# A change to a kernel

A Trainium2 kernel in raw Bass. Each change is traced through the code before it is run; then its result is given, and at the end why.

## The inputs

From the reference program:

~~~python
kernel_name = 'mk_macaron_d2_jaxref_r8_e0b0c8'
~~~

The reference program's inputs, by name, type and shape:

~~~text
L0_attn_x: float32 [4, 512, 128]
L0_attn_wq: float32 [128, 128]
L0_attn_wk: float32 [128, 128]
L0_attn_wv: float32 [128, 128]
L0_attn_out_w: float32 [128, 128]
L0_attn_out_b: float32 [128]
L0_ffn_q_node_w: float32 [15, 128]
L0_ffn_q_node_b: float32 [15]
L0_ffn_q_w1: float32 [16, 128, 64]
L0_ffn_q_b1: float32 [16, 64]
L0_ffn_q_w2: float32 [16, 64, 128]
L0_ffn_q_b2: float32 [16, 128]
L0_ffn_k_node_w: float32 [15, 128]
L0_ffn_k_node_b: float32 [15]
L0_ffn_k_w1: float32 [16, 128, 64]
L0_ffn_k_b1: float32 [16, 64]
L0_ffn_k_w2: float32 [16, 64, 128]
L0_ffn_k_b2: float32 [16, 128]
L0_ffn_v_node_w: float32 [15, 128]
L0_ffn_v_node_b: float32 [15]
L0_ffn_v_w1: float32 [16, 128, 64]
L0_ffn_v_b1: float32 [16, 64]
L0_ffn_v_w2: float32 [16, 64, 128]
L0_ffn_v_b2: float32 [16, 128]
L1_attn_norm_w: float32 [128]
L1_attn_W_in: float32 [128, 512]
L1_attn_conv_w: float32 [256, 4]
L1_attn_conv_b: float32 [256]
L1_attn_W_x: float32 [256, 96]
L1_attn_W_dt: float32 [64, 256]
L1_attn_b_dt: float32 [256]
L1_attn_A_log: float32 [256, 16]
L1_attn_D: float32 [256]
L1_attn_W_out: float32 [256, 128]
L1_ffn_gate_w: float32 [8, 128]
L1_ffn_gate_bias: float32 [8]
L1_ffn_w1: float32 [8, 256, 128]
L1_ffn_w2: float32 [8, 128, 256]
L1_ffn_w3: float32 [8, 256, 128]
L1_ffn_sw1: float32 [256, 128]
L1_ffn_sw2: float32 [128, 256]
L1_ffn_sw3: float32 [256, 128]
~~~

## The kernel

This version passes the check below. Parts that the changes do not touch are left out, as marked.

~~~python
from contextlib import ExitStack
import numpy as np
import concourse.bass as bass
from concourse import mybir
F32 = mybir.dt.float32
F32R = mybir.dt.float32r
BF16 = mybir.dt.bfloat16
ALU = mybir.AluOpType
ACT = mybir.ActivationFunctionType
AX_X = mybir.AxisListType.X
P = 128
T = 512
NT = T // P
BATCHES = 4
PAIRS = BATCHES // 2
LEAVES, LEAF_W, TREES = 16, 64, 3
# ... lines 17 to 21 left out
HEADS, DH, SLOTS = 16, 8, 6
NSTATE, NHALF = 16, 2
C_RING, C_LOADS = 3, 8
EPS = 1e-5
LEAF_SCALE = float(np.float32(1.0) / np.sqrt(P).astype(np.float32))
HALF_ROOT = float(np.sqrt(np.float32(0.5)))
HEAD_SCALE = float(1.0 / np.sqrt(np.float32(DH)))
# ... lines 29 to 31 left out
UNITS_OF_EXPERTS = [u for u, (kind, _) in enumerate(UNITS) if kind == "moe"]
UNITS_OF_HEADS = [u for u, (kind, _) in enumerate(UNITS) if kind == "mha"]
# ... lines 34 to 36 left out
QUADS = HEADS // 4
SLOTS_4 = [(0, 0, 4)] + [(qt, h, n) for qt, n in ((1, 2), (2, 1), (3, 1)) for h in range(0, 4, n)]
NS1 = len(SLOTS_4)
STEPS_4 = 2 * NT
NS2 = QUADS * STEPS_4
def heads_plan():
# ... lines 43 to 47 left out
    plan = {step: [] for step in range(-1, 2 * NS2 + 1)}
# ... lines 49 to 51 left out
    for step in range(2 * NS2):
# ... lines 53 to 65 left out
        if step == NS2 + 7:
            plan[step].append(("ctr", 0, 0))
        if step == NS2 + 9:
            plan[step].append(("out", 0, 0))
    plan[2 * NS2] = [("rows", 1, QUADS - 1), ("ctr", 1, 0), ("out", 1, 0)]
# ... lines 71 to 79 left out
POOL_STAGES = {0: "guess", 8: "exp 0", 9: "exp 1", 10: "exp 2", 11: "exp 3"}
# ... lines 81 to 85 left out
HEAD_DVE_STAGES = {0: "stats", 2: "rows", 6: "low", 7: "first", 9: "second", 10: "third", 11: "fourth", 12: "k first",
                   14: "k second", 15: "k rest", 16: "k last"}
# ... lines 88 to 92 left out
SPLIT_AT = {(0, i): n for n, i in enumerate(range(8, 24, 2))}
SPLIT_AT.update({(1, i): 8 + n for n, i in enumerate((10, 12, 14))})
SMALL_AT = 8
MOE_LAG = 2
ATTEND_AT = {0: [("values", 0)], 1: [("score", 2), ("turn", 1)], 3: [("turn", 2), ("score", 3)],
# ... lines 98 to 101 left out
HEAD_RESIDUALS = ["third", "fourth", "k rest", "k last"]
HEAD_LAG = {0: -6, 1: 11}
KEYS_LATER = 2
def stage_at(table, i, kind, host):
# ... lines 106 to 115 left out
    if kind == "mamba":
        table = {n: name for n, name in table.items() if name in ("stats", "guess", "rows", "turn", "high", "low")}
    return table.get(i)
MAX_ROW = SLOTS * DH
class Signal:
    def __init__(self, sem, kind, per, step=1):
        self.sem, self.kind, self.per, self.step = sem, kind, per, step
        self.made = 0
    def by(self, instruction):
        self.made += 1
        instruction.then_inc(self.sem, self.step)
    def at(self, k, i):
        assert 0 <= k * self.per + i < self.per * COUNT[self.kind]
        return (k * self.per + i + 1) * self.step
    def whole(self):
        assert self.made == self.per * COUNT[self.kind], (self.made, self.per, self.kind)
def program(nc, A, out):
    with ExitStack() as ctx:
        def sb(name, shape, dt=F32, stack=ctx):
            return stack.enter_context(nc.sbuf_tensor(name, shape, dt))
        def sem(name):
            return ctx.enter_context(nc.semaphore(name))
        bank = ctx.enter_context(nc.psum_tensor("bank", [P, 8, T], F32))
# ... lines 139 to 151 left out
        out_b = sb("out_b", [P, P])
        half = sb("half", [P, NT, EXPERTS])
        euler = sb("euler", [P, NT, EXPERTS])
        wx = sb("wx", [P, NHALF, 96])
        wdt = sb("wdt", [64, NHALF, P])
        wout = sb("wout", [P, NHALF, P])
        taps = sb("taps", [P, 4, P])
        col = sb("col", [P, 20])
        leaf_thr, node_b, norm_w = (col[:, i:i + 1] for i in range(3))
        conv_w = col[:, 5:13].rearrange("p (m c) -> p m c", m=NHALF)
        conv_b, b_dt, d_skip = col[:, 13:15], col[:, 15:17], col[:, 17:19]
        amat = sb("amat", [P, NHALF, NSTATE])
# ... lines 164 to 171 stand in the diff
        xT = [sb(f"xT_{s}", [P, 2, T], F32R) for s in "hl"]
        R = sb("R", [P, 2, TREES, T], BF16)
        xm = [R[:, p, 0:2, :].rearrange("p a t -> p (a t)").bitcast(F32).rearrange("p (t d) -> p t d", t=NT)
              for p in range(2)]
        comb = [R[0:EXPERTS, p, 0:2, :].rearrange("p a t -> p (a t)").bitcast(F32) for p in range(2)]
        cmp = [R[:, p, 1:3, :].rearrange("p a t -> p (a t)").bitcast(F32)
               .rearrange("p (c t a b) -> p c t a b", c=2, t=NT, a=EXPERTS) for p in range(2)]
        dbit = sb("dbit", [96, T], BF16)
        st = sb("st", [P, NT, 6])
        mv = sb("mv", [P, NT, 2])
        small = sb("small", [P, 13, NT])
        preload, gmax, gsum, grec, shift = (small[:, i, :] for i in (0, 9, 10, 11, 12))
# ... lines 184 to 232 left out
        a_v = sb("a_v", [P, NT, HEADS, 32], F32, s)
        a_p = sb("a_p", [P, 4, 2, T], F32, s)
# ... lines 235 to 245 left out
        a_vs = sb("a_vs", [P, NT, P], F32, s)
# ... lines 247 to 251 left out
        def q_of(h):
            return a_qs[h // 8][:, h % 8 // 2, :]
        def k_of(h):
            return a_ks[h // 8][:, h % 8, :]
# ... lines 256 to 281 left out
        def sig(name, kind, per, step=1):
            signals.append(Signal(sem(name), kind, per, step))
            return signals[-1]
# ... lines 285 to 355 left out
        a_vst = sig("a_vst", "mha", 1)
        a_vok = sig("a_vok", "mha", 2)
        a_fin = sig("a_fin", "mha", 1)
        a_wr = sig("a_wr", "mha", 12, 16)
        a_ldq = [sig(f"a_ldq_{n}", "mha", 1, 16) for n in range(2)]
        a_ldk = [sig(f"a_ldk_{n}", "mha", 2, 16) for n in range(2)]
        a_rld = sig("a_rld", "pair", 1, 16)
        a_s1 = sig("a_s1", "mha", QUADS * NS1)
        a_m1 = sig("a_m1", "mha", QUADS * NS1)
        a_mpt = sig("a_mpt", "mha", QUADS)
        a_mtr = sig("a_mtr", "mha", QUADS)
        a_mok = sig("a_mok", "mha", QUADS)
        a_mwr = sig("a_mwr", "mha", QUADS, 16)
# ... lines 369 to 374 stand in the diff
        a_norm = sig("a_norm", "mha", 4)
        a_ctr = sig("a_ctr", "mha", 1)
        a_cok = sig("a_cok", "mha", 1)
        a_out = sig("a_out", "mha", 1)
        n_in = sig("n_in", "mamba", 4)
        n_fill = sig("n_fill", "pair", 1)
        n_xps = sig("n_xps", "mamba", 2)
        n_cvs = sig("n_cvs", "mamba", 1)
        n_cvp = sig("n_cvp", "mamba", 1)
        n_sil = sig("n_sil", "mamba", 4)
        n_xdb = sig("n_xdb", "mamba", 1)
        n_dtc = sig("n_dtc", "mamba", 1)
# ... lines 387 to 433 left out
                eng.wait_ge(unit_done, done_before(u + 1))
        def batch_of(u):
            return 2 * (u // PER_PAIR) + UNITS[u][1]
        def smalls(eng):
            eng.wait_ge(small_in, 16 * NSMALL)
            eng.wait_ge(init_done, 1)
        def drive(i):
            return bank[:, (0, 1, 6)[i % 3], :]
        def other_projection(p, m):
            return bank[:, (4, 2)[p] + m, :]
        def gate_bank(p, m):
            return bank[:, (2 + m, (7, 6)[m])[p], :]
        def dtx_rows(c):
            return bank[:, 4 + c // 2, c % 2 * NHALF * P:(c % 2 + 1) * NHALF * P]
        def job_bank(i):
            return (4, 5, 2, 3)[i % 4] if i < RING_OF_4 else 4 + i % 2
        def flat(ap):
            return ap.rearrange("p a b -> p (a b)")
        block = ctx.enter_context(nc.Block())
        NSMALL, NEARLY = 10, 4
        @block.sync
        def _(sp):
            def load(dst, src, signal):
                return sp.dma_start(dst, src).then_inc(signal, 16)
            def batch(b):
                load(X[:, b], A["x"][b].rearrange("t p d -> p t d"), x_in[b])
            def tree_weights(t, which):
                load(stage_fw[:, t, which, :], A[("fw1", "fw2")[which]][:, t * M1 * P:(t + 1) * M1 * P],
                     fw_in[2 * t + which])
            def head_rows(k, side):
# ... lines 464 to 468 left out
                for slot, n, part in PART_RUNS:
                    for odd in range(2):
                        src = a_parts[64 * odd:64 * odd + 64]
                        src = src[:, part:part + 1].to_broadcast([64, n, T]) if side == 0 else src[:, 0:n]
                        dst = stack_dram[side, odd, DH * slot:DH * (slot + n)]
                        a_wr.by(sp.dma_start(dst.rearrange("(c d) h t -> (d h) c t", c=n), src))
            def half_queries(k, n):
                sp.wait_ge(a_wr.sem, a_wr.at(k, 5))
                pairs = slice(4 * n, 4 * n + 4)
                a_ldq[n].by(sp.dma_start(a_qs[n][:], stack_dram[0].rearrange("o r h t -> (o r) h t")[:, pairs]))
            def half_keys(k, n):
                sp.wait_ge(a_wr.sem, a_wr.at(k, 11))
                pairs = slice(4 * n, 4 * n + 4)
                for odd in range(2):
                    a_ldk[n].by(sp.dma_start(a_ks[n][64 * odd:64 * odd + 64, odd::2], stack_dram[1, odd][:, pairs]))
            def state_rows(k):
# ... lines 485 to 487 left out
                n_b0.by(sp.dma_start(n_brow, c_dram[0:1].to_broadcast([P, T])))
                for j in range(C_LOADS):
# ... lines 490 to 495 left out
                    n_cld[j % C_RING].by(sp.dma_start(n_cs[:, j % C_RING],
                                                      c_dram[NSTATE + 2 * j:NSTATE + 2 * j + 2].unsqueeze(0).to_broadcast([P, 2, T])))
            def combine_rows(k, p):
# ... lines 499 to 501 left out
                for n in range(EXPERTS // 2):
# ... lines 503 to 506 left out
                    m_cld[n].by(sp.dma_start(m_c[p][n],
                                             comb_dram[p, 2 * n:2 * n + 2].unsqueeze(0).to_broadcast([P, 2, T])))
            batch(0)
            for dst, name in ((col, "col"), (ident, "ident"), (tree, "tree")):
# ... lines 511 to 513 left out
            load(stage_b[:], A["bias"], bias_in)
# ... lines 515 to 520 left out
            small = [(t[:], name) for t, name in ((owT, "owT"), (wx, "wx"), (wdt, "wdt"), (wout, "wout"),
                                                  (amat, "a_log"), (gate_b, "gate_b"), (tri, "tri"),
                                                  (out_b, "out_b"), (cbf, "cbf"), (mw2, "mw2"))]
# ... lines 524 to 528 left out
            for side, name in enumerate(("q_rows", "k_rows")):
                for odd in range(2):
                    load(stack_dram[side, odd, MAX_ROW:], A[name][:, odd], rows_in)
            for n, what in enumerate(SPLITS):
# ... lines 533 to 536 left out
            for u, (kind, p) in enumerate(UNITS):
                k = kth[u]
                if kind == "mha":
# ... lines 540 to 543 left out
                    for quad in range(QUADS):
                        if p == 0 and quad == 3:
                            sp.wait_ge(a_s2.sem, a_s2.at(k, NS2 // 2 - 1))
# ... lines 547 to 559 left out
                        if p == 1 and quad == 0:
                            sp.wait_ge(a_s2.sem, a_s2.at(k - 1, NS2 - 1))
# ... lines 562 to 585 left out
        def _(pool):
            pool.memset(half[:], -0.5).then_inc(half_done, 1)
            pool.memset(euler[:], float(np.exp(np.float32(1.0)))).then_inc(init_done, 1)
            pool.wait_ge(half_done, 1)
            def expand(t):
                b_exp.by(nc.gpsimd.tensor_tensor(
                    b1w[:, t].rearrange("p (l h) -> p l h", l=LEAVES),
                    b1c[:, t:t + 1, :].to_broadcast([P, LEAVES, LEAF_W]),
                    block_of[:].unsqueeze(2).to_broadcast([P, LEAVES, LEAF_W]), ALU.mult))
# ... lines 595 to 597 left out
            def prologue(u, stage):
                if u == NU:
                    return
                kind, p = UNITS[u]
                k = kth[u]
                if stage == "guess":
                    pool.wait_ge(g_var.sem, g_var.at(u, 0))
                    w = norms(u)
                    g_rsq.by(nc.gpsimd.tensor_tensor(y0[:, 0:w], ve[:, 0:w], half[:, 0:w, 0:NT], ALU.pow))
                if stage in EXPS and kind == "moe" and UNITS[u - 1][0] == "moe":
                    t = EXPS.index(stage)
                    pool.wait_ge(e_sub.sem, e_sub.at(k, 0))
                    e_exp.by(nc.gpsimd.tensor_tensor(gexp[:, t], euler[:, t], glog[:, t], ALU.pow))
            def hand_over(u, i):
                if u + 1 < NU:
                    prologue(u + 1, stage_at(POOL_STAGES, i, UNITS[u + 1][0], UNITS[u][0]))
            def blank(pair, n):
                for odd in range(2):
# ... lines 616 to 621 stand in the diff
            for t in range(TREES):
                expand(t)
            pool.wait_ge(early_in, 16 * NEARLY)
            for c in range(4):
                tap(c)
            for u, (kind, p) in enumerate(UNITS):
                k = kth[u]
                if kind == "ffn":
                    prologue(u + 1, "guess")
                    if u + 1 < NU and UNITS[u + 1][0] == "mha":
                        if k == 1:
                            pool.wait_ge(w_lo.sem, w_lo.at(0, len(SPLITS) - 1))
                        pool.wait_ge(g_rsq.sem, g_rsq.at(u + 1, 0))
                        blank(kth[u + 1] // 2, 0)
                if kind == "moe":
                    for i in range(MSTEPS):
                        hand_over(u, i - MOE_LAG * p)
                if kind == "mha":
                    if p == 0:
# ... lines 641 to 654 stand in the diff
                    else:
                        pool.wait_ge(n_o.sem, n_o.at(k - 1, 0))
                    for i in range(2 * NSTATE):
                        pool.wait_ge(n_scan.sem, n_scan.at(k, i))
                        j = i // 4
                        if i % 4 == 0:
                            pool.wait_ge(n_cld[j % C_RING].sem, n_cld[j % C_RING].at(k, j // C_RING))
                        if i >= 4:
                            pool.wait_ge(n_ya.sem, n_ya.at(k, i - 4))
                        n_hcs.by(nc.gpsimd.tensor_tensor(n_hc[:, i % 4, :], n_h[:, i % 4, :],
                                                         n_cs[:, j % C_RING, i // 2 % 2, :], ALU.mult))
                        if i % 2 == 1:
# ... lines 667 to 669 left out
        def _(act):
# ... lines 671 to 675 left out
            def decay():
                act.activation(amat[:], amat[:], ACT.Exp).then_inc(amat_done, 1)
# ... lines 678 to 687 left out
            def prologue(u, stage):
                if u == NU:
                    return
                kind, p = UNITS[u]
                k = kth[u]
                if stage == "norm":
                    act.wait_ge(g_off.sem, g_off.at(kth[u - 1], 0))
                    for t in range(NT):
                        ins = act.activation(xm[p][:, t, :] if kind == "mamba" else xn[:, p, t, :], X[:, batch_of(u), t, :],
                                             ACT.Identity, bias=shift[:, t:t + 1],
                                             scale=rstd[:, norms(u) - 1, t:t + 1])
                    g_xn.by(ins)
                if stage == "high":
                    act.wait_ge(g_tr.sem, g_tr.at(u, 0))
                    g_xh.by(act.activation(xT[0][:, p, :], bank[:, 7, :], ACT.Copy,
                                           scale=norm_w if kind == "mamba" else 1.0))
                if stage == "exp 0" and kind == "moe" and UNITS[u - 1][0] != "moe":
                    act.wait_ge(e_sub.sem, e_sub.at(k, 0))
                    for t in range(NT):
                        e_exp.by(act.activation(gexp[:, t], glog[:, t], ACT.Exp))
                if stage in HEAD_PARTS and kind == "mha":
                    side, c = divmod(HEAD_PARTS.index(stage), 3)
                    if c == 0:
                        act.wait_ge(a_rotd.sem, a_rotd.at(k, side))
                    else:
                        act.wait_ge(a_res.sem, a_res.at(k, 2 * side + c - 1))
                    if side == 1 and c == 0:
                        act.wait_ge(a_wr.sem, a_wr.at(k, 5))
                    a_prt.by(act.activation(a_parts[:, c, :], a_rot(p)[0], ACT.Copy))
            def ffn(u, k):
                p = UNITS[u][1]
                for i in range(STEPS + 1):
# ... lines 720 to 724 left out
                    if after_heads(u) and i < 3:
                        job, _, n = HEADS_PLAN[2 * NS2][i]
# ... lines 727 to 760 left out
            def probs(k, qt):
                act.wait_ge(f_max.sem, f_max.at(k, qt))
                if qt >= 2:
                    act.wait_ge(f_ptr.sem, f_ptr.at(k, qt - 2))
                f_prob.by(act.activation(f_p[:, qt % 2, :], bank[:, 5, :], ACT.Exp, bias=f_s[:, 1, qt:qt + 1],
                                         scale=LEAF_SCALE, accum_out=f_s[:, 2, qt:qt + 1]))
            def copy_pT(k, qt):
                act.wait_ge(f_ptr.sem, f_ptr.at(k, qt))
                f_pok.by(act.activation(f_pT[:, :, qt * P:(qt + 1) * P],
# ... lines 770 to 780 left out
                    hand_over(u, i - MOE_LAG * p)
                act.wait_ge(m_s2.sem, m_s2.at(k, MSTEPS - 1))
                m_y.by(act.activation(m_yT[:], bank[:, 6, :], ACT.Copy))
            def mha(u, k):
                p = UNITS[u][1]
                if p == 0:
                    for job, x, n in HEADS_PLAN[-1]:
                        head_job(k, job, n)
                    hand_over(u, 5)
                for s_ in range(NS2):
                    at = NS2 * p + s_
                    w = T - s_ // 2 % NT * P
                    act.wait_ge(a_s2.sem, a_s2.at(k, s_))
                    if at >= 4:
                        act.wait_ge(a_pv.sem, a_pv.at(k - p, (at - 4) // 2))
                    b = 2 * (s_ % 2)
                    a_e2.by(act.activation(a_p[:, s_ % 4, :, 0:w], bank[:, b:b + 2, 0:w], ACT.Exp))
                    if at % 8 == 2 and at >= 8:
                        heads_out(k - p, at // 8 - 1)
                    for job, x, n in HEADS_PLAN[at]:
                        head_job(k - p + x, job, n)
                    if s_ >= HEAD_LAG[p] + 5 and s_ >= 1:
                        hand_over(u, s_ - HEAD_LAG[p])
                if p == 1:
                    heads_out(k - 1, 2 * QUADS - 1)
            def head_job(k, job, n):
                b = job_bank(HEADS_JOBS.index((job, k % 2, n)))
                if job == "turn":
                    act.wait_ge(a_mtr.sem, a_mtr.at(k, n))
                    if n >= 1 or k % 2 == 1:
                        act.wait_ge(a_mwr.sem, a_mwr.at(k, n - 1))
                    a_mok.by(act.activation(a_mT, bank[0:12, b, 0:T // 2].bitcast(BF16), ACT.Copy))
                if job == "vals":
                    act.wait_ge(a_vpr.sem, a_vpr.at(k, 0))
                    if k % 2 == 1:
                        act.wait_ge(a_vok.sem, a_vok.at(k - 1, 1))
                    a_vst.by(act.activation(flat(a_vs[:]), bank[:, b, :], ACT.Copy))
# ... lines 818 to 820 left out
            def heads_out(k, quad):
                act.wait_ge(a_pv.sem, a_pv.at(k, NT * quad + NT - 1))
# ... lines 823 to 827 left out
            def mamba(u, k):
# ... lines 829 to 841 left out
                n_sil.by(act.activation(n_xc[p][:, 1], bank[:, 5, :], ACT.Silu, bias=conv_b[:, 1:2]))
                if p == 1:
                    gate(1)
                act.activation(preload, half[:, 0, 0:NT], ACT.Exp)
                act.wait_ge(n_xdb.sem, n_xdb.at(k, 0))
                n_dtc.by(act.activation(n_dtr, bank[0:64, 4, :], ACT.Copy))
                for m in range(2):
                    act.wait_ge(n_dtp.sem, n_dtp.at(k, m))
                    n_abss.by(act.activation(n_abs[:, m, :], bank[:, m, :], ACT.Abs, bias=b_dt[:, m:m + 1]))
                act.wait_ge(n_abss.sem, n_abss.at(k, 1))
                n_us.by(act.activation(n_u, n_abs, ACT.Exp, scale=-1.0))
                act.wait_ge(n_us.sem, n_us.at(k, 0))
                for m in range(2):
                    n_lns.by(act.activation(n_ln[:, m], n_u[:, m], ACT.Ln, bias=1.0))
# ... lines 856 to 866 left out
            def decays(k, i):
                if i >= 4:
                    act.wait_ge(n_scan.sem, n_scan.at(k, i - 4))
                n_das.by(act.activation(n_da[:, i % 4, :], n_dt[:, i % 2, :], ACT.Exp,
# ... lines 871 to 877 left out
            def hand_over(u, i):
                if u + 1 < NU:
                    prologue(u + 1, stage_at(ACT_STAGES, i, UNITS[u + 1][0], UNITS[u][0]))
            for stage in ACT_STAGES.values():
                prologue(0, stage)
# ... lines 883 to 885 left out
            for u, (kind, p) in enumerate(UNITS):
# ... lines 887 to 889 left out
        def _(dve):
# ... lines 891 to 932 left out
            def prologue(u, stage):
# ... lines 934 to 962 left out
                if kind == "ffn":
                    if stage == "first":
                        dve.wait_ge(t_sc.sem, t_sc.at(k, 0))
                        t_bit.by(V.tensor_scalar(dbit[:], bank[0:96, 7, :], node_b[0:96], 0.0, ALU.add, ALU.is_ge))
                    if stage in ("second", "third", "fourth"):
                        t = ("second", "third", "fourth").index(stage)
                        dve.wait_ge(t_cnt.sem, t_cnt.at(k, t))
                        t_sel.by(V.tensor_scalar(R[:, p, t, :], bank[:, 7, :], leaf_thr, None, ALU.is_ge))
# ... lines 971 to 975 left out
                if kind == "moe":
# ... lines 977 to 981 left out
                    if stage == "fourth":
                        dve.wait_ge(e_exp.sem, e_exp.at(k, NT - 1))
                        scores(*router(u, p)[:4])
# ... lines 985 to 991 left out
            def per_token(v):
                return v.unsqueeze(2).to_broadcast([P, NT, EXPERTS])
# ... lines 994 to 1000 left out
            def scores(grec, gsc, gbi, gbo):
# ... lines 1002 to 1004 left out
                step(V.tensor_tensor(gbi, gsc, gate_b[:].unsqueeze(1).to_broadcast([P, NT, EXPERTS]), ALU.add))
                if gbo is not gbi:
                    step(V.tensor_copy(gbo, gbi))
            def ranks(gbi, gbo, more, same):
                full = [P, NT, EXPERTS, EXPERTS]
                other = gbo.unsqueeze(2).to_broadcast(full)
                own = gbi.unsqueeze(3).to_broadcast(full)
                V.tensor_tensor(more, other, own, ALU.is_gt)
                step(V.tensor_tensor(same, other, own, ALU.is_equal))
                step(V.tensor_tensor(same, same, tri[:].unsqueeze(1).to_broadcast(full), ALU.mult))
# ... lines 1015 to 1020 left out
            def ffn(u, k, p):
                for i in range(STEPS):
# ... lines 1023 to 1025 left out
                    if after_heads(u) and i < 3:
                        job, _, which = HEADS_PLAN[2 * NS2][i]
# ... lines 1028 to 1064 left out
            def weighted(k, b):
# ... lines 1066 to 1069 left out
                for qt in range(NT):
                    ins = V.scalar_tensor_tensor(X[:, b, qt, :], bank[:, 4, qt * P:(qt + 1) * P], f_s[:, 4, qt:qt + 1],
                                                 X[:, b, qt, :], ALU.mult, ALU.add)
                step(ins)
            def score_max(k, qt):
                dve.wait_ge(f_sco.sem, f_sco.at(k, qt))
                step(V.tensor_reduce(f_s[:, 0, qt:qt + 1], bank[:, 5, :], AX_X, ALU.max))
                f_max.by(V.tensor_scalar(f_s[:, 1, qt:qt + 1], f_s[:, 0, qt:qt + 1], -LEAF_SCALE, None, ALU.mult))
# ... lines 1078 to 1107 left out
            def mha(u, k, p):
                b = batch_of(u)
                if p == 0:
                    for n, (job, x, which) in enumerate(HEADS_PLAN[-1]):
# ... lines 1112 to 1117 left out
                V.tensor_tensor(X[:, b], X[:, b], out_b[:].unsqueeze(1).to_broadcast([P, NT, P]), ALU.add)
                for s_ in range(NS2):
                    for job, x, which in HEADS_PLAN[NS2 * p + s_]:
                        head_job(k - p + x, job, which, b - p + x)
                    if s_ >= HEAD_LAG[p] and s_ >= 1:
                        hand_over(u, s_ - HEAD_LAG[p])
            def normalise(k, g):
# ... lines 1125 to 1130 left out
                step(V.reciprocal(a_rec[:], src[:, :, :, DH]))
                a_norm.by(V.tensor_tensor(a_rows[:, :, 32 * g:32 * g + 32].rearrange("p t (c d) -> p t c d", d=DH),
                                          src[:, :, :, 0:DH], a_rec[:].unsqueeze(3).to_broadcast([P, NT, 4, DH]),
# ... lines 1134 to 1148 left out
            def head_job(k, job, n, batch):
# ... lines 1150 to 1155 left out
                if job == "slot":
                    quad, (qt, h0, nh) = n // NS1, SLOTS_4[n % NS1]
                    w = (qt + 1) * P
                    dve.wait_ge(a_s1.sem, a_s1.at(k, n))
                    src = bank[:, job_bank(HEADS_JOBS.index((job, k % 2, n))), 0:nh * w].rearrange("p (h w) -> p h w", w=w)
                    a_m1.by(V.tensor_reduce(a_mx[:, quad, qt, h0:h0 + nh], src, AX_X, ALU.max, negate=True))
# ... lines 1162 to 1248 left out
            def hand_over(u, i):
                if u + 1 < NU:
                    prologue(u + 1, stage_at(DVE_STAGES, i, UNITS[u + 1][0], UNITS[u][0]))
            for stage in DVE_STAGES.values():
                prologue(0, stage)
                first_splits(stage)
            for u, (kind, p) in enumerate(UNITS):
# ... lines 1256 to 1258 left out
        def _(pe):
            mm = nc.tensor.matmul
            pe.wait_ge(early_in, 16 * NEARLY)
            def product(dst, w, x, start=True, stop=True):
                mm(dst, w[0], x[0], start=start, stop=False)
                mm(dst, w[0], x[1], start=False, stop=False)
                return mm(dst, w[1], x[0], start=False, stop=stop)
# ... lines 1266 to 1273 left out
            def prologue(u, stage):
                if u == NU:
                    return
                kind, p = UNITS[u]
                k = kth[u]
                if stage == "turn":
                    pe.wait_ge(g_xn.sem, g_xn.at(u, 0))
                    src = xm[p] if kind == "mamba" else xn[:, p]
                    g_tr.by(rows(lambda t: bank[:, 7, t * P:(t + 1) * P], lambda t: src[:, t, :], ident[:]))
                if kind == "ffn":
                    if stage == "first":
                        pe.wait_ge(g_xl.sem, g_xl.at(u, 0))
                        t_sc.by(product(bank[0:96, 7, :], [rw[0][:, 0:96], rw[1][:, 0:96]], xs(p)))
                    if stage == "second":
                        pe.wait_ge(t_bit.sem, t_bit.at(k, 0))
                        t_cnt.by(mm(bank[:, 7, :], tree[:, 0, :], dbit[:], start=True, stop=True))
                    if stage in ("third", "fourth"):
                        t = ("third", "fourth").index(stage) + 1
                        pe.wait_ge(t_sel.sem, t_sel.at(k, t - 1))
                        t_cnt.by(mm(bank[:, 7, :], tree[:, t, :], dbit[:], start=True, stop=True))
                if kind == "mha" and stage in HEAD_ROTATIONS:
                    n = HEAD_ROTATIONS.index(stage)
                    if n == 0:
                        pe.wait_ge(w_lo.sem, w_lo.at(0, SPLITS.index("aw")))
                        pe.wait_ge(g_xl.sem, g_xl.at(u, 0))
                    else:
                        pe.wait_ge(a_took.sem, a_took.at(k, n - 1))
                    a_proj.by(product(bank[:, 7, :], [aw[c][:, n, :] for c in range(2)], xs(p)))
                if kind == "moe":
                    if stage == "first":
                        pe.wait_ge(g_xl.sem, g_xl.at(u, 0))
                        for t in range(NT):
                            x = [xT[c][:, p, t * P:(t + 1) * P] for c in range(2)]
                            ins = product(bank[:, 7, t * EXPERTS:(t + 1) * EXPERTS], x,
                                          [rw[0][:, 96:104], rw[1][:, 96:104]])
                        e_log.by(ins)
                    if stage == "weights":
                        pe.wait_ge(e_prt.sem, e_prt.at(k, 0))
                        e_tr.by(rows(lambda t: bank[0:EXPERTS, 7, t * P:(t + 1) * P], lambda t: gcmb[:, t, :], ident[:]))
# ... lines 1313 to 1315 left out
            def ffn(u, k, p):
# ... lines 1317 to 1319 left out
                for i in range(STEPS + 2):
                    if i < STEPS:
# ... lines 1322 to 1331 left out
                        f_s1.by(mm(b, b1w[:, t, m * P:(m + 1) * P], R[:, p, t, :], start=False, stop=True))
                    if i >= 2:
# ... lines 1334 to 1343 left out
                        if m == 0:
                            mm(acc, b2w[:, t, :], R[:, p, t, :], start=True, stop=False)
                        f_s2.by(product(acc, [fw2[c][:, t, m, :] for c in range(2)],
                                        [f_h[c][:, i2 % 4, :] for c in range(2)], start=False, stop=m == M1 - 1))
                    if after_heads(u) and i < 3:
                        job, _, which = HEADS_PLAN[2 * NS2][i]
# ... lines 1350 to 1361 left out
            def attend(k, items):
                for what, qt in items:
                    if what == "values":
                        pe.wait_ge(f_evh.sem, f_evh.at(k, 2))
                        f_vtr.by(back(3, f_vT))
                    else:
                        {"score": score, "turn": turn, "weigh": weigh}[what](k, qt)
            def score(k, qt):
                if qt == 0:
                    pe.wait_ge(f_evl.sem, f_evl.at(k, 1))
                else:
                    pe.wait_ge(f_prob.sem, f_prob.at(k, qt - 1))
                f_sco.by(product(bank[:, 5, :], [f_q[c][:, qt * P:(qt + 1) * P] for c in range(2)],
                                 [f_k[c][:] for c in range(2)]))
            def turn(k, qt):
                pe.wait_ge(f_prob.sem, f_prob.at(k, qt))
                if qt:
                    pe.wait_ge(f_pok.sem, f_pok.at(k, qt - 1))
                f_ptr.by(rows(lambda t: bank[:, 6, t * P:(t + 1) * P],
                              lambda t: f_p[:, qt % 2, t * P:(t + 1) * P], ident[:]))
            def weigh(k, qt):
                pe.wait_ge(f_pok.sem, f_pok.at(k, qt))
                pe.wait_ge(f_vok.sem, f_vok.at(k, 0))
                for kt in range(NT):
                    ins = mm(bank[:, 4, qt * P:(qt + 1) * P], f_pT[:, kt, qt * P:(qt + 1) * P], f_v[:, kt, :],
                             start=kt == 0, stop=kt == NT - 1)
                f_pv.by(ins)
            def moe(u, k, p):
# ... lines 1390 to 1393 left out
                for i in range(MSTEPS + 2):
# ... lines 1395 to 1404 left out
                    if i >= 2:
# ... lines 1406 to 1410 left out
                        m_s2.by(mm(bank[:, 6, :], mw2[:, e, m, :], m_h[:, i2 % 3, :],
# ... lines 1412 to 1424 left out
            def mha(u, k, p):
                if p == 0:
                    ready(u)
                    for job, x, which in HEADS_PLAN[-1]:
                        head_job(k, job, which)
                    hand_over(u, 4)
                for s_ in range(NS2 + 3 * p):
                    at = NS2 * p + s_
                    if s_ < NS2:
                        g, kt, pair = s_ // (2 * NT), s_ // 2 % NT, s_ % 2
                        w = T - kt * P
                        if s_ % STEPS_4 == 0:
                            pe.wait_ge(a_mld[g].sem, a_mld[g].at(k, 1))
                        if at >= 2:
                            pe.wait_ge(a_e2.sem, a_e2.at(k, s_ - 2))
# ... lines 1440 to 1448 stand in the diff
                    if at >= 3 and at % 2 == 1:
                        weigh_heads(k - p, (at - 3) // 2)
                    if s_ > HEAD_LAG[p] and 1 <= s_ < NS2:
                        hand_over(u, s_ - HEAD_LAG[p])
# ... lines 1453 to 1459 stand in the diff
                    pe.wait_ge(a_fill.sem, a_fill.at(k // 2, 4))
                if kt == 0 and g in (0, 3):
                    pe.wait_ge(a_vok.sem, a_vok.at(k + x, g // 3))
                for c in range(4):
                    ring = (2 * tile + c // 2) % 4
                    ins = mm(bank[32 * c:32 * c + 32, 6, kt * P:T], a_v[:, kt, 4 * g + c, :],
                             a_p[:, ring, c % 2, 0:T - kt * P], start=kt == 0, stop=kt == NT - 1)
                a_pv.by(ins)
            def rows_of_half(k, n):
                pe.wait_ge(a_fill.sem, a_fill.at(k // 2, 2 * n + 1))
                pe.wait_ge(a_ldq[n].sem, a_ldq[n].at(k, 0))
                pe.wait_ge(a_ldk[n].sem, a_ldk[n].at(k, 1))
            def bank_free(k, i):
                if i < RING_OF_4:
                    i -= 2
                if i >= 2:
                    job, x, n = HEADS_JOBS[i - 2]
                    signal = {"slot": a_m1, "turn": a_mok, "rows": a_norm, "vals": a_vst, "ctr": a_cok, "out": a_fin}[job]
                    pe.wait_ge(signal.sem, signal.at(k + x, n))
            def head_job(k, job, n):
                i = HEADS_JOBS.index((job, k % 2, n))
                b = job_bank(i)
                bank_free(k - k % 2, i)
                if job == "vals":
                    pe.wait_ge(g_xl.sem, g_xl.at(UNITS_OF_HEADS[k], 0))
                    p = k % 2
                    for t in range(NT):
                        ins = product(bank[:, b, t * P:(t + 1) * P], [xT[c][:, p, t * P:(t + 1) * P] for c in range(2)],
                                      [aw[c][:, 4, :] for c in range(2)])
                    a_vpr.by(ins)
                if job == "slot":
                    quad, (qt, h0, nh) = n // NS1, SLOTS_4[n % NS1]
                    if n % (2 * NS1) == 0:
                        rows_of_half(k, quad // 2)
                    w = (qt + 1) * P
                    for c in range(nh):
                        h = 4 * quad + h0 + c
                        mm(bank[:, b, c * w:(c + 1) * w], q_of(h)[:, qt * P:(qt + 1) * P], k_of(h)[:, 0:w],
                           start=True, stop=False)
                        ins = mm(bank[:, b, c * w + qt * P:(c + 1) * w], identb, mask_qk, start=False, stop=True)
                    a_s1.by(ins)
                if job == "turn":
                    pe.wait_ge(a_mpt.sem, a_mpt.at(k, n))
                    tr = bank[0:12, b, 0:T // 2].bitcast(BF16)
                    a_mtr.by(rows(lambda t: tr[:, t * P:(t + 1) * P], lambda t: flat(a_mp[:, n, t]), identb))
                if job == "rows":
                    pe.wait_ge(a_osb.sem, a_osb.at(k, n))
                    a_otr.by(back(b, a_o))
                if job == "ctr":
                    pe.wait_ge(a_norm.sem, a_norm.at(k, QUADS - 1))
                    a_ctr.by(rows(lambda t: bank[:, b, t * P:(t + 1) * P], lambda t: a_rows[:, t, :], ident[:]))
                if job == "out":
                    pe.wait_ge(a_cok.sem, a_cok.at(k, 0))
                    for t in range(NT):
                        ins = mm(bank[:, b, t * P:(t + 1) * P], a_o[:, t * P:(t + 1) * P], owT[:], start=True, stop=True)
# ... lines 1515 to 1518 left out
            def convolve(k):
                pe.wait_ge(n_xps.sem, n_xps.at(k, 1))
                pe.wait_ge(n_fill.sem, n_fill.at(k // 2, 0))
                for c in range(4):
                    ins = mm(bank[:, 5, :], taps[:, c, :], n_xp[:, 1, c:c + T], start=c == 0, stop=c == 3)
# ... lines 1524 to 1531 left out
            def gather(k, i):
                pe.wait_ge(n_hcs.sem, n_hcs.at(k, i))
                n_ya.by(mm(bank[:, 2 + i % 2, :], ident[:], n_hc[:, i % 4, :], start=i < 2, stop=i >= 2 * NSTATE - 2))
            def out_of_states(k, p):
# ... lines 1536 to 1538 left out
                for t in range(NT):
                    for m in range(2):
                        ins = mm(bank[:, 7, t * P:(t + 1) * P], n_db[:, m, t * P:(t + 1) * P], wout[:, m, :],
                                 start=m == 0, stop=m == 1)
                n_o.by(ins)
            def mamba(u, k, p):
                last = 2 * NSTATE - 1
# ... lines 1546 to 1554 left out
                else:
                    project(k, p, 2)
                    convolve(k)
                    gather(k - 1, last - 3)
                    gather(k - 1, last - 2)
                    pe.wait_ge(n_scan.sem, n_scan.at(k - 1, last - 2))
# ... lines 1561 to 1563 left out
                for m in range(2):
                    pe.wait_ge(n_sil.sem, n_sil.at(k, 2 - p + m))
                    ins = mm(bank[0:96, 4, :], wx[:, m, :], n_xc[p][:, m, :], start=m == 0, stop=m == 1)
                n_xdb.by(ins)
                if p == 1:
                    gather(k - 1, last - 1)
                    gather(k - 1, last)
                pe.wait_ge(n_dtc.sem, n_dtc.at(k, 0))
                for m in range(2):
                    n_dtp.by(mm(bank[:, m, :], wdt[:, m, :], n_dtr, start=True, stop=True))
                for c in range(NT):
                    for m in range(2):
                        ins = mm(bank[:, 5, c * NSTATE:(c + 1) * NSTATE], n_xc[p][:, m, c * P:(c + 1) * P],
# ... lines 1577 to 1589 left out
                for i in range(2, last + 1):
                    back_to_scan(k, p, i)
                    if p == 0 and i >= last - 1:
                        if i == last - 1:
                            ready(u + 1)
                        project(k + 1, 1, i + 1 - last)
# ... lines 1596 to 1601 left out
                for i in range(last + 1, last + 5):
# ... lines 1603 to 1605 left out
            def hand_over(u, i):
                if u + 1 < NU:
                    prologue(u + 1, stage_at(PE_STAGES, i, UNITS[u + 1][0], UNITS[u][0]))
            for stage in PE_STAGES.values():
                prologue(0, stage)
            for u, (kind, p) in enumerate(UNITS):
                {"ffn": ffn, "moe": moe, "mha": mha, "mamba": mamba}[kind](u, kth[u], p)
                unit_end(pe, u)
        for signal in signals:
            signal.whole()
def constants():
    f, half = np.float32, P // 2
    pos = np.arange(T, dtype=f)
    freqs = (f(1.0) / f(10000.0) ** (np.arange(half, dtype=f) / f(half))).astype(f)
    angle = pos[:, None] * freqs[None, :]
    sin, cos = np.sin(angle).astype(f).T, np.cos(angle).astype(f).T
    rope = np.stack([np.concatenate([cos, cos]), np.concatenate([-sin, sin])], 1)
# ... lines 1623 to 1629 stand in the diff
    for leaf in range(LEAVES):
        node = leaf + LEAVES - 1
        while node:
            up = (node - 1) // 2
            path[up, leaf] = 1 if node == 2 * up + 2 else -1
            path[LEAVES - 1, leaf] += node == 2 * up + 1
            node = up
    tree = np.zeros((96, TREES, P), f)
    thr = np.full(P, -0.5, f)
    thr[0:32] = 0.5
    for t in range(TREES):
        tree[32 * t:32 * t + LEAVES, t, 0:LEAVES] = -path
        for c in range(1, 4):
            tree[32 * t:32 * t + LEAVES, t, 32 * c:32 * c + LEAVES] = path
    big = np.zeros((P, TREES * (LEAF_W + P)), f)
    big[0:LEAVES, 0:TREES * LEAF_W] = -2.0 ** 100
    block_of = np.tile(np.eye(32, LEAVES, dtype=f), (4, 1))
    tri = np.broadcast_to(np.tril(np.ones((EXPERTS, EXPERTS), f), -1), (P, EXPERTS, EXPERTS))
    bf = np.dtype("bfloat16")
    def parts(v):
        got = []
        for _ in range(3):
            got.append(v.astype(bf).astype(f))
            v = v - got[-1]
        return got
    slopes = np.array([2.0 ** (-8.0 * (i + 1) / HEADS) for i in range(HEADS)], f)
    q_rows, k_rows = np.zeros((2, 16, HEADS, T), f)
    k_rows[0:3] = 1
    even = pos - pos % 2
    for n, part in enumerate(parts(slopes)):
        for c, v in enumerate((even, pos - even)):
            q_rows[3 + 2 * n + c] = part[:, None]
            k_rows[3 + 2 * n + c] = v[None, :]
    for n, part in enumerate(parts(-slopes[:, None] * pos[None, :])):
        q_rows[9 + n] = part
        k_rows[9 + n] = 1
# ... lines 1666 to 1672 stand in the diff
    const, thr = constants()
    by_dim = np.arange(P).reshape(HEADS // 2, 2, DH).transpose(1, 2, 0).reshape(-1)
    f = np.float32
    def zeros(*shape):
        return np.zeros(shape, f)
    d = dict(const)
    d["rope"] = const["rope"][by_dim]
    d["x"] = a["L0_attn_x"].reshape(BATCHES, NT, P, P)
    fw1, fw2, bias = zeros(P, TREES, M1 * P), zeros(P, TREES, M1, P), const["bias"]
    rw, col = zeros(P, 96 + EXPERTS), zeros(P, 20)
    for t, n in enumerate("qkv"):
        fw1[:, t] = a[f"L0_ffn_{n}_w1"].transpose(1, 0, 2).reshape(P, -1)
# ... lines 1685 to 1687 left out
        for c in range(1, 4):
            bias[32 * c:32 * c + LEAVES, t * LEAF_W:(t + 1) * LEAF_W] = a[f"L0_ffn_{n}_b1"]
            at = TREES * LEAF_W + t * P
            bias[32 * c:32 * c + LEAVES, at:at + P] = a[f"L0_ffn_{n}_b2"]
# ... lines 1692 to 1699 left out
    d["aw"] = np.stack([wq[:, by_dim], np.roll(wq, P // 2, 1)[:, by_dim], wk[:, by_dim],
                        np.roll(wk, P // 2, 1)[:, by_dim], wv], 1)
    d["owT"] = a["L0_attn_out_w"].T
    d["out_b"] = np.broadcast_to(a["L0_attn_out_b"], (P, P))
# ... lines 1704 to 1710 left out
    for at, name in ((13, "conv_b"), (15, "b_dt"), (17, "D")):
        col[:, at:at + 2] = a[f"L1_attn_{name}"].reshape(NHALF, P).T
    d["gate_b"] = np.broadcast_to(a["L1_ffn_gate_bias"], (P, EXPERTS))
    d.update(fw1=fw1.reshape(P, -1), fw2=fw2.reshape(P, -1), bias=bias, rw=rw, col=col, mw=mw.reshape(P, -1), mw2=mw2)
# ... lines 1715 to 1731 left out
~~~

## The check

Each version is built for the chip and then run in the instruction-level simulator with its race detector on. The run must end, and the outputs must be finite and agree with the reference within bounds. A version can fail by a data race, a semaphore race, a deadlock, NaN or inf, wrong values, a read of memory that it has not written, or a refusal by the build. The simulator fills memory that was never written with NaN and refuses most reads of bytes that still belong to an earlier tile.

## Change 1, to the kernel above

~~~diff
--- before.py
+++ after.py
@@ -164,8 +164,8 @@
         gate_b = sb("gate_b", [P, EXPERTS])
         tri = sb("tri", [P, EXPERTS, EXPERTS])
         ident = sb("ident", [P, P])
-        cbf = sb("cbf", [P, 3, P], BF16)
-        identb, mask_qk, mask_kq = cbf[:, 0, :], cbf[:, 1, :], cbf[:, 2, :]
+        cbf = sb("cbf", [P, 2, P], BF16)
+        identb, mask_qk = cbf[:, 0, :], cbf[:, 1, :]
         tree = sb("tree", [96, TREES, P], BF16)
         X = sb("X", [P, BATCHES, NT, P])
         xn = sb("xn", [P, 2, NT, P])
@@ -369,6 +369,7 @@
         a_mld = [sig(f"a_mld_{n}", "mha", 2, 16) for n in range(QUADS)]
         a_s2 = sig("a_s2", "mha", NS2)
         a_e2 = sig("a_e2", "mha", NS2)
+        a_seen = sig("a_seen", "mha", NS2)
         a_pv = sig("a_pv", "mha", 4 * NT)
         a_osb = sig("a_osb", "mha", 4)
         a_otr = sig("a_otr", "mha", 4)
@@ -616,6 +617,13 @@
                     other = a_ks[n][64 * (1 - odd):64 * (1 - odd) + 64, odd::2]
                     a_fill.by(nc.gpsimd.memset(other.bitcast(F32), 0.0))
                     pool.wait_ge(a_fill.sem, a_fill.at(pair, 2 * n + odd))
+            def values(k, n):
+                pool.wait_ge(a_vst.sem, a_vst.at(k, 0))
+                if k % 2 == 1:
+                    pool.wait_ge(a_pv.sem, a_pv.at(k - 1, (11, 15)[n]))
+                heads = (slice(0, 12), slice(12, 16))[n]
+                a_vok.by(nc.gpsimd.tensor_copy(
+                    a_v[:, :, heads, 0:DH], a_vs[:].rearrange("p t (h d) -> p t h d", d=DH)[:, :, heads]))
             prologue(0, "guess")
             pool.wait_ge(bias_in, 32)
             pool.wait_ge(b_hi.sem, b_hi.at(0, 2))
@@ -641,14 +649,19 @@
                         blank(k // 2, 1)
                         a_fill.by(nc.gpsimd.memset(a_v[:, :, :, DH:32], 1.0))
                         prologue(u + 1, "guess")
-                    pool.wait_ge(a_vst.sem, a_vst.at(k, 0))
-                    for n, heads in enumerate((slice(0, 12), slice(12, 16))):
-                        if p == 1:
-                            pool.wait_ge(a_pv.sem, a_pv.at(k - 1, (11, 15)[n]))
-                        a_vok.by(nc.gpsimd.tensor_copy(
-                            a_v[:, :, heads, 0:DH], a_vs[:].rearrange("p t (h d) -> p t h d", d=DH)[:, :, heads]))
-                    if p == 1:
-                        prologue(u + 1, "guess")
+                        values(k, 0)
+                        values(k, 1)
+                    for s_ in range(NS2):
+                        pool.wait_ge(a_e2.sem, a_e2.at(k, s_))
+                        tile = a_p[:, s_ % 4, :, 0:P]
+                        a_seen.by(nc.gpsimd.affine_select(tile, tile, [[0, 2], [1, P]], ALU.is_ge, 0.0,
+                                                          base=0, channel_multiplier=-1))
+                        if p == 0 and s_ == NS2 - 4:
+                            values(k + 1, 0)
+                        if p == 1 and s_ == 4:
+                            values(k, 1)
+                        if p == 1 and s_ == HEAD_LAG[1] + 2:
+                            prologue(u + 1, "guess")
                 if kind == "mamba":
                     if p == 0:
                         n_fill.by(nc.gpsimd.memset(n_xp[:, :, 0:3], 0.0))
@@ -1440,9 +1453,8 @@
                         for n in range(2):
                             h = 4 * g + 2 * pair + n
                             b = 2 * (s_ % 2) + n
-                            mm(bank[:, b, 0:w], k_of(h)[:, kt * P:(kt + 1) * P], q_of(h)[:, kt * P:T],
-                               start=True, stop=False)
-                            ins = mm(bank[:, b, 0:P], identb, mask_kq, start=False, stop=True)
+                            ins = mm(bank[:, b, 0:w], k_of(h)[:, kt * P:(kt + 1) * P], q_of(h)[:, kt * P:T],
+                                     start=True, stop=True)
                         a_s2.by(ins)
                         for job, x, which in HEADS_PLAN[at]:
                             head_job(k - p + x, job, which)
@@ -1453,7 +1465,7 @@
             def weigh_heads(k, tile):
                 quad, kt = divmod(tile, NT)
                 x, g = divmod(quad, QUADS)
-                pe.wait_ge(a_e2.sem, a_e2.at(k, 2 * tile + 1))
+                pe.wait_ge(a_seen.sem, a_seen.at(k, 2 * tile + 1))
                 if kt == 0 and quad >= 1:
                     pe.wait_ge(a_osb.sem, a_osb.at(k, quad - 1))
                 if tile == 0:
@@ -1623,7 +1635,6 @@
     eye = np.eye(P, dtype=f)
     later = np.arange(P)[None, :] > np.arange(P)[:, None]
     mask_qk = np.where(later, f(-1e9), f(0))
-    mask_kq = np.where(later.T, f(-1e9), f(0))
     path = np.zeros((LEAVES, LEAVES), f)
     depth = LEAVES.bit_length() - 1
     path[LEAVES - 1] = -depth
@@ -1666,7 +1677,7 @@
     def by_parity(rows):
         return rows.reshape(16, HEADS // 2, 2, T).transpose(0, 2, 1, 3).astype(bf)
     return {"rope": rope, "ident": eye, "tri": tri,
-            "cbf": np.stack([eye, mask_qk, mask_kq], 1).astype(bf), "tree": tree.astype(bf), "bias": big,
+            "cbf": np.stack([eye, mask_qk], 1).astype(bf), "tree": tree.astype(bf), "bias": big,
             "block_of": block_of.astype(bf),
             "q_rows": by_parity(q_rows), "k_rows": by_parity(k_rows)}, thr
 def layouts(a):
~~~

### Trace

1. The hunks in order:
   - `cbf` shrinks from three planes to two and `mask_kq` goes.
   - A new signal `a_seen` is added, kind "mha", NS2 per unit, made by Pool.
   - A Pool helper `values(k, n)` copies `a_vs` into `a_v` and makes `a_vok`.
   - Pool's mha branch runs `values` at new places, and per step runs `affine_select` in place on `a_p[:, s_ % 4, :, 0:P]`. The "guess" for p = 1 moves to step 13.
   - PE's score matmul becomes one start/stop matmul, without the mask matmul, in banks 2*(s_%2)+n.
   - `weigh_heads` waits on `a_seen` instead of `a_e2`.
   - The host tables drop `mask_kq`.

2. Shapes of `cbf`. The host stack is now [P, 2, P], and the tile is `[P, 2, P]`. `identb` and `mask_qk` keep planes 0 and 1. The only printed use of plane 2 was the removed matmul. This closes.

3. Direction of the mask. The score bank has keys on partitions and queries on the free axis. The old mask put -1e9 where `later.T[r, c]`, that is r > c. The select value is `0 - partition + column`, kept where >= 0, so c >= r is kept. `[[0, 2], [1, P]]` matches the [P, 2, P] view of both heads. The two agree, diagonal included.

4. Legality. `a_p` is F32 in SBUF, so Pool does not touch PSUM. The Trainium skill forbids Pool PSUM. Each select works on its own partitions, so the skill's warning about Pool cores reading another core's partitions does not apply.

5. Ring order on `a_p`. ACT writes slot s_%4, then makes `a_e2`. Pool waits `a_e2.at(k, s_)`, rewrites columns 0:P and makes `a_seen`. PE waits `a_seen.at(k, 2*tile+1)`.
   - Tile 0 waits for index 1, value 2 at k = 0, so both slots are done.
   - Tile 16 asks index 33, which is unit k+1's step 1.
   - Tile 31 asks index 63, the last of the pair.

   Columns P: and up come from ACT; Pool's own wait on `a_e2` carries that order to PE. ACT reuses a slot only after `a_pv.at(k - p, (at - 4) // 2)`: at 4 waits for tile 0, which read slots 0 and 1 after Pool. No race.

6. Count of signals. `a_seen` is made NS2 = 32 times per mha unit, as declared. `a_vok` comes in the order (k,0), (k,1), (k+1,0), (k+1,1), two per unit, matching `per` = 2 and the monotone values of `at`.

7. Can Pool stall the chain at `values(k + 1, 0)`, step 28 of p = 0? It needs `a_pv(k, 11)`, which needs `a_seen` 23, already made. It also needs `a_vst(k+1, 0)`, from the "vals" job of the second unit. That job's step is among left-out lines of the plan. PE's tile 14 at step 31 needs `a_seen` 29, so a "vals" job after that would jam; the printed lines do not place it there.

8. The other two moves. At p = 1, step 4, `values(k, 1)` needs `a_pv(k-1, 15)`, which needs `a_seen` 31 of the first unit, made earlier. Its consumer is g = 3, tile 28. "guess" at step 13 follows `a_e2` 13. DVE's "rows" at 11 + 2 = 13 waits for it after that step's jobs; `a_s2` 13 is issued by PE before its own step-13 jobs, and ACT's step 13 needs tile (45 - 4)//2 = 20, hence `a_seen` 41, Pool step 9. No cycle is seen here.

9. PSUM accumulation. `start=True, stop=True` on a whole w columns clears and overwrites, and nothing later adds to it. Exp reads 0:w. This closes.

10. What does Exp now see in the upper corner? Formerly the mask was added before `ACT.Exp`, so masked places gave exp(-1e9) = 0. Now masked keys reach Exp raw, and are replaced only afterwards. The stabilising maximum still comes from `mask_qk` slots (`a_m1`, ALU.max, negated), so it covers causal keys only. A future key can exceed it.

11. Size of that excess. `q_rows[3..]` holds the slope parts against key positions, and `q_rows[9..]` holds -slope * query position, so the bias is slope * (key - query), positive for future keys. `slopes[0]` = 2^(-8/16) = 0.7071. In a diagonal block the largest distance is 127, at column 0 and partition 127: 0.7071 * 127 = 89.8. fp32 exp overflows above ln(3.403e38) = 88.72.

12. The content terms. The exponent is 89.8 plus q·k(127) minus the causal maximum, which for query 0 is q·k(0). Overflow needs that difference to stay above about -1.08. Distance 126 gives 89.10 and distance 125 gives 88.39, so a small positive difference suffices. One diagonal block of head 0 has one cell at distance 127, two at 126 and three at 125. There are 4 key tiles and 4 batches, so 96 such cells. In the blocks with kt = 0, query 0 has only key 0 as causal, so its maximum is not raised by others. At least one of these 96 exceeding 88.72 is close to certain unless q·k is strongly skewed.

13. Does the later select excuse it? The select writes 0.0 where the test fails, so the inf need not reach the weighted sum. But `a_e2` has already left inf in `a_p` in SBUF, as the output of an ACT instruction. Step 3's correct mask acts one instruction too late for finiteness on the way.

14. Weighing. The ring order and direction of the mask close. The unseen place of "vals" leaves a small hang risk. The overflow follows from printed constants: head 0, exponent about 89.8 against 88.72, met first at the opening diagonal block's Exp. The forecast is an inf on the way; if only outputs were watched, the select would hide it.

Verdict before the run: it produces NaN or inf (chance of passing: 27 in 100).

### Result

The version produced NaN or inf.

~~~text
NonfiniteError: dt.float32@bank_set:[[4096, 128], [1, 1024]]_acted has 6 nonfinite elements, 0.00457763671875%
~~~

## Trying a fix

Steps 10 to 12 found it: the message's 128 partitions by 1024 columns are two banks at w = T, with 6 infinite results of `ACT.Exp`. A repair must lower the exponent per query, which softmax cancels; raising the maximum through `mask_qk` does so without a new instruction.

~~~diff
--- before.py
+++ after.py
@@ -1635,5 +1635,5 @@
     eye = np.eye(P, dtype=f)
     later = np.arange(P)[None, :] > np.arange(P)[:, None]
-    mask_qk = np.where(later, f(-1e9), f(0))
+    mask_qk = np.where(later, f(-1e9), f(40))
     path = np.zeros((LEAVES, LEAVES), f)
     depth = LEAVES.bit_length() - 1
~~~

Every query's maximum becomes at least its diagonal-block causal maximum plus 40, so about 89.8 drops to 49.8 plus the content difference. The same maximum serves all keys of a query and divides out with the ones columns. Sums near exp(-40) stay normal in fp32, and 40 is exact in BF16. The remaining risks are a content difference near 39, slight extra rounding, and a hang or race that the infinity hid, such as the unseen place of the "vals" job. Chance of passing: 80 in 100.

The patched version passed the check.

The run confirms that the check passes with the select kept on Pool and that the "vals" job does not hang there; the patched version was not run on a chip. The patch cures the fault for content differences up to about 38.9. It gives up range at the low end, where terms about 47 below the maximum can become subnormal. The message says only nonfinite, but lowering a finite exponent by 40 removes an overflow and would not remove a NaN, so the passing run bears out the overflow. Some of the lines that carry `a_mx` into the query rows are left out; the printed code shows the negated maximum, the "turn" jobs of PE and ACT and the rows of ones in `k_rows[0:3]`. The word "must" in the try is too strong: adding the mask before `ACT.Exp`, as the kernel did before the change, also prevents the overflow.

## Why change 1 failed

The deciding rule is the check's refusal of nonfinite results, together with the code's arithmetic: a maximum taken over causal keys bounds no future key. Before the change, `mm(bank[:, b, 0:P], identb, mask_kq, ...)` added -1e9 to the future keys before `ACT.Exp`, so their exp was 0. On a chip, by the code, the select would write 0.0 over each such cell before PE reads it, so likely only the checker objects; not run.

The trace in hindsight. The forecast was right. Steps 10 to 12 decided it, and their numbers hold when recounted: 0.7071 * 127 = 89.80, the margin is -1.08, and 6 cells by 4 key tiles by 4 batches is 96.

The result settles step 12's doubt whether q·k would pull every such cell below the limit: it did not. It agrees with step 13 that a later select does not excuse the overflow. Step 7 left the place of "vals" open because the plan's lines are left out, and step 8's wait of "rows" on the guess also rests on left-out lines. The failing run settled neither. The patched version keeps Pool's loop and both moves and ran to the end, so neither hangs in the simulator.

To carry over. When a causal mask is moved from before an exponential to after it, check the largest exponent at the masked places: a maximum taken over causal keys does not bound future keys, and a slope * distance bias grows towards them.
